# Attention over tiled heads: more probability tiles transposed by DMA, with the split and transposed buffers doubled and the value matmuls of those jobs issued later

A Trainium2 kernel in raw Bass, reviewed for correctness before it was run.

## The reference

~~~python
import numpy as np
import jax
import jax.numpy as jnp
def _softmax(x, axis=-1):
    return jax.nn.softmax(x, axis=axis)
def _gelu(x):
    return jax.nn.gelu(x, approximate=True)
def _silu(x):
    return jax.nn.silu(x)
def _sigmoid(x):
    return jax.nn.sigmoid(x)
def _layernorm(x, axis=-1, eps=1e-05):
    m = jnp.mean(x, axis=axis, keepdims=True)
    v = jnp.var(x, axis=axis, keepdims=True)
    return (x - m) / jnp.sqrt(v + eps)
def _scatter_add(tgt, idx, src, axis=0):
    return tgt.at[idx].add(src)
def _segment_sum(src, seg, n):
    return jax.ops.segment_sum(src, seg, n)
kernel_name = 'mk_xattn_ffn_d1_seqx_r2_16bc8c'
def setup_inputs(seed: int=0):
    np.random.seed(seed)
    _w = jnp.asarray
    def _rec_inputs():
        import jax
        import jax.numpy as jnp
        _rk = jax.random.key(seed)
        x = -0.0003929 + 0.9999 * jax.random.normal(jax.random.fold_in(_rk, 1), (4, 1024, 1024), jnp.float32)
        _lenS = 1024 - jax.random.randint(jax.random.fold_in(_rk, 7), (4,), 0, max(1, 1024 // 4) + 1, jnp.int32)
        _lenS2 = 1024 - jax.random.randint(jax.random.fold_in(_rk, 8), (4,), 0, max(1, 1024 // 4) + 1, jnp.int32)
        _ctx_2048P = jax.random.normal(jax.random.fold_in(_rk, 11), (4, 16, 1024), jnp.float32)
        _ctx_2048c = jax.random.dirichlet(jax.random.fold_in(_rk, 511), 0.3 * jnp.ones((16,), jnp.float32), (4, 1024))
        _ctx_2048t = jnp.einsum('bsk,bkd->bsd', _ctx_2048c, _ctx_2048P)
        _ctx_2048t = _ctx_2048t * jax.lax.rsqrt(jnp.mean(jnp.square(_ctx_2048t)) + 1e-12) * 0.953939
        ctx_2048 = 2.81802e-05 + 1.00001 * (_ctx_2048t + 0.3 * jax.random.normal(jax.random.fold_in(_rk, 611), (4, 1024, 1024), jnp.float32))
        return (x, ctx_2048)
    x, ctx_2048 = _rec_inputs()
    def _L0_xattn_setup():
        import jax, jax.numpy as jnp
        import numpy as np
        HIDDEN = 1024
        NUM_HEADS = 16
        HEAD_DIM = HIDDEN // NUM_HEADS
        CHUNK = 512
        SCALE = HEAD_DIM ** (-0.5)
        def _chunked_causal_attention(q, k, v):
            B, H, S, D = q.shape
            n_chunks = S // CHUNK
            kc = k.reshape(B, H, n_chunks, CHUNK, D).transpose(2, 0, 1, 3, 4)
            vc = v.reshape(B, H, n_chunks, CHUNK, D).transpose(2, 0, 1, 3, 4)
            j0s = jnp.arange(n_chunks) * CHUNK
            q_idx = jnp.arange(S)[:, None]
            k_off = jnp.arange(CHUNK)[None, :]
            out0 = jnp.zeros_like(q)
            m0 = jnp.full((B, H, S, 1), -jnp.inf, dtype=q.dtype)
            s0 = jnp.zeros((B, H, S, 1), dtype=q.dtype)
            def step(carry, inputs):
                out, m, s = carry
                kj, vj, j0 = inputs
                scores = jnp.einsum('bhqd,bhkd->bhqk', q, kj) * SCALE
                causal = j0 + k_off > q_idx
                scores = jnp.where(causal[None, None], -jnp.inf, scores)
                chunk_max = scores.max(axis=-1, keepdims=True)
                new_m = jnp.maximum(m, chunk_max)
                exp_old = jnp.exp(m - new_m)
                exp_c = jnp.exp(scores - new_m)
                new_s = s * exp_old + exp_c.sum(axis=-1, keepdims=True)
                out = out * (s / new_s) * exp_old + jnp.einsum('bhqk,bhkd->bhqd', exp_c / new_s, vj)
                return ((out, new_m, new_s), None)
            (out, _, _), _ = jax.lax.scan(step, (out0, m0, s0), (kc, vc, j0s))
            return out
        key = jax.random.key(seed)
        kq, kk, kv = jax.random.split(key, 3)
        B, S = (2, 2048)
        return {'query': jax.random.normal(kq, (B, S, HIDDEN), dtype=jnp.float32), 'key': jax.random.normal(kk, (B, S, HIDDEN), dtype=jnp.float32), 'value': jax.random.normal(kv, (B, S, HIDDEN), dtype=jnp.float32)}
    _L0_xattn_all = _L0_xattn_setup()
    _L0_xattn_in = {k: v for k, v in _L0_xattn_all.items() if k in ()}
    del _L0_xattn_all
    def _L0_ffn_setup():
        import jax, jax.numpy as jnp
        import numpy as np
        NBITS = 4
        OUT_F = 1024
        IN_F = 1024
        def _bit_ste(w, nbits):
            step = float(2 ** nbits - 1)
            w = jnp.clip(w, -1.0, 1.0)
            return jnp.round(jnp.abs(w) * step) / step * jnp.sign(w)
        key = jax.random.key(seed)
        ks = jax.random.split(key, 6)
        ex = np.arange(NBITS - 1, -1, -1)
        exps = jnp.asarray(2.0 ** ex / (2.0 ** NBITS - 1), dtype=jnp.float32)
        inp = {'input': jax.random.normal(ks[0], (8, 1024, IN_F), dtype=jnp.float32), 'pweight': jax.random.normal(ks[1], (OUT_F, IN_F, NBITS), dtype=jnp.float32), 'nweight': jax.random.normal(ks[2], (OUT_F, IN_F, NBITS), dtype=jnp.float32), 'exps': exps, 'bexps': exps, 'mask_weight': jnp.ones((NBITS,), dtype=jnp.float32), 'scale': jnp.array([0.05], dtype=jnp.float32), 'pbias': jax.random.uniform(ks[3], (OUT_F, NBITS), dtype=jnp.float32, minval=0.0, maxval=float(2 ** NBITS - 1)) // 1.0 % 2.0, 'nbias': jax.random.uniform(ks[4], (OUT_F, NBITS), dtype=jnp.float32, minval=0.0, maxval=float(2 ** NBITS - 1)) // 1.0 % 2.0, 'biasscale': jnp.array([0.05], dtype=jnp.float32)}
        return inp
    _L0_ffn_all = _L0_ffn_setup()
    _L0_ffn_in = {k: v for k, v in _L0_ffn_all.items() if k in ('pweight', 'nweight', 'exps', 'bexps', 'mask_weight', 'scale', 'pbias', 'nbias', 'biasscale')}
    del _L0_ffn_all
    return {'x': x, 'ctx_2048': ctx_2048, 'L0_ffn_pweight': _L0_ffn_in['pweight'], 'L0_ffn_nweight': _L0_ffn_in['nweight'], 'L0_ffn_exps': _L0_ffn_in['exps'], 'L0_ffn_bexps': _L0_ffn_in['bexps'], 'L0_ffn_mask_weight': _L0_ffn_in['mask_weight'], 'L0_ffn_scale': _L0_ffn_in['scale'], 'L0_ffn_pbias': _L0_ffn_in['pbias'], 'L0_ffn_nbias': _L0_ffn_in['nbias'], 'L0_ffn_biasscale': _L0_ffn_in['biasscale']}
def reference(x, ctx_2048, L0_ffn_pweight, L0_ffn_nweight, L0_ffn_exps, L0_ffn_bexps, L0_ffn_mask_weight, L0_ffn_scale, L0_ffn_pbias, L0_ffn_nbias, L0_ffn_biasscale):
    import jax
    import jax.numpy as jnp
    def _L0_xattn_ref(query, key, value):
        import jax, jax.numpy as jnp
        import numpy as np
        HIDDEN = 1024
        NUM_HEADS = 16
        HEAD_DIM = HIDDEN // NUM_HEADS
        CHUNK = 512
        SCALE = HEAD_DIM ** (-0.5)
        def _chunked_causal_attention(q, k, v):
            B, H, S, D = q.shape
            n_chunks = S // CHUNK
            kc = k.reshape(B, H, n_chunks, CHUNK, D).transpose(2, 0, 1, 3, 4)
            vc = v.reshape(B, H, n_chunks, CHUNK, D).transpose(2, 0, 1, 3, 4)
            j0s = jnp.arange(n_chunks) * CHUNK
            q_idx = jnp.arange(S)[:, None]
            k_off = jnp.arange(CHUNK)[None, :]
            out0 = jnp.zeros_like(q)
            m0 = jnp.full((B, H, S, 1), -jnp.inf, dtype=q.dtype)
            s0 = jnp.zeros((B, H, S, 1), dtype=q.dtype)
            def step(carry, inputs):
                out, m, s = carry
                kj, vj, j0 = inputs
                scores = jnp.einsum('bhqd,bhkd->bhqk', q, kj) * SCALE
                causal = j0 + k_off > q_idx
                scores = jnp.where(causal[None, None], -jnp.inf, scores)
                chunk_max = scores.max(axis=-1, keepdims=True)
                new_m = jnp.maximum(m, chunk_max)
                exp_old = jnp.exp(m - new_m)
                exp_c = jnp.exp(scores - new_m)
                new_s = s * exp_old + exp_c.sum(axis=-1, keepdims=True)
                out = out * (s / new_s) * exp_old + jnp.einsum('bhqk,bhkd->bhqd', exp_c / new_s, vj)
                return ((out, new_m, new_s), None)
            (out, _, _), _ = jax.lax.scan(step, (out0, m0, s0), (kc, vc, j0s))
            return out
        B, S, _ = query.shape
        q = query.reshape(B, S, NUM_HEADS, HEAD_DIM).transpose(0, 2, 1, 3)
        k = key.reshape(B, S, NUM_HEADS, HEAD_DIM).transpose(0, 2, 1, 3)
        v = value.reshape(B, S, NUM_HEADS, HEAD_DIM).transpose(0, 2, 1, 3)
        out = _chunked_causal_attention(q, k, v)
        return out.transpose(0, 2, 1, 3).reshape(B, S, HIDDEN)
    def _L0_ffn_ref(input, pweight, nweight, exps, bexps, mask_weight, scale, pbias, nbias, biasscale):
        import jax, jax.numpy as jnp
        import numpy as np
        NBITS = 4
        OUT_F = 1024
        IN_F = 1024
        def _bit_ste(w, nbits):
            step = float(2 ** nbits - 1)
            w = jnp.clip(w, -1.0, 1.0)
            return jnp.round(jnp.abs(w) * step) / step * jnp.sign(w)
        temp = 1.0
        mask = jax.nn.sigmoid(mask_weight)
        soft = jax.nn.sigmoid(temp * pweight) - jax.nn.sigmoid(temp * nweight)
        weight = jnp.einsum('oin,n->oi', soft, exps * mask) * scale[0]
        bias_raw = jnp.einsum('on,n->o', pbias - nbias, bexps)
        bias = _bit_ste(bias_raw, NBITS) * biasscale[0]
        return jnp.einsum('bsi,oi->bso', input, weight) + bias
    x = x + _L0_xattn_ref(_layernorm(x, axis=-1), ctx_2048, ctx_2048)
    x = x + _L0_ffn_ref(_layernorm(x, axis=-1), L0_ffn_pweight, L0_ffn_nweight, L0_ffn_exps, L0_ffn_bexps, L0_ffn_mask_weight, L0_ffn_scale, L0_ffn_pbias, L0_ffn_nbias, L0_ffn_biasscale)
    return x
_drawn_inputs = setup_inputs
def setup_inputs(seed=0):
    import zlib
    import numpy as np
    out = dict(_drawn_inputs(seed))
    spreads = {'L0_ffn_mask_weight': (1.0, 0.6)}
    factors = {'L0_ffn_bexps': 4.447, 'L0_ffn_pbias': 4.604, 'L0_ffn_nbias': 4.522}
    for name, (base, spread) in spreads.items():
        noise = np.random.default_rng([zlib.crc32(name.encode()), seed]).standard_normal(out[name].shape)
        drawn = base * np.exp(spread * noise) if base else spread * noise
        out[name] = jnp.asarray(drawn.astype(out[name].dtype))
    for name, factor in factors.items():
        out[name] = (out[name] * factor).astype(out[name].dtype)
    return out
~~~

## The kernel before

This version passed the check below.

Parts that the change does not touch are left out, as marked.

~~~python
import math
from contextlib import ExitStack
import concourse.bass as bass
from concourse import mybir
ALU = mybir.AluOpType
ACT = mybir.ActivationFunctionType
AX_X = mybir.AxisListType.X
F32 = mybir.dt.float32
F16 = mybir.dt.float16
BF16 = mybir.dt.bfloat16
P = 128
B, SEQ, DM = 4, 1024, 1024
NT = SEQ // P
TILES = B * NT
RING = 7
H, D = 16, 64
KT_N = DM // P
NBITS = 4
EPS = 1e-5
SCALE = D ** -0.5
P_SCALE = 1024.0
MASKED = -1e30
ROUND = 1.5 * 2 ** 23
GROUP = 4
GROUPS = H // GROUP
HPJ = [4, 4, 2, 2, 1, 1, 1, 1]
HEAD_STRIDE = [128, 256, 512, 512, 1024, 1024, 1024, 1024]
V_PLACES, K_PLACES = 10, 9
WCH = 256
CHUNKS = 32
UNITS = CHUNKS // 2
PAIRS = 6
class Job:
    def __init__(self, n, t, q, chunk0, turned):
        self.n, self.t, self.q = n, t, q
        self.i = t % NT
        self.heads = HPJ[self.i]
        self.head0 = q * self.heads
        self.keys = (self.i + 1) * P
        self.par = n % 2
        self.blocks = blocks = self.heads * (self.i + 1)
        self.d = turned if self.heads < 3 and t > 3 and q > 0 and q % 3 == 0 else None
        count = -(-blocks // 4) if self.d is None else 0
        size = -(-blocks // count) if count else 0
        self.chunks = [(chunk0 + c, range(size * c, min(size * c + size, blocks))) for c in range(count)]
        self.group = GROUPS * t + self.head0 // GROUP
        self.opens_group = self.head0 % GROUP == 0
        self.closes_group = (self.head0 + self.heads) % GROUP == 0
JOBS, FIRST = [], []
for _t in range(TILES):
    FIRST.append(len(JOBS))
    for _q in range(H // HPJ[_t % NT]):
        JOBS.append(Job(len(JOBS), _t, _q, sum(len(j.chunks) for j in JOBS), sum(j.d is not None for j in JOBS)))
FIRST.append(len(JOBS))
TURNED = [j for j in JOBS if j.d is not None]
LAST_OF_GROUP = [j.n for j in JOBS if j.closes_group]
def steps(t):
    return FIRST[t + 1] - FIRST[t]
def batch_end(t):
    return FIRST[(t // NT + 1) * NT]
def linear_plan(t):
    if t == 3:
        return [(0, 4, 4)]
    if t == 4:
        return [(1, 2, 14)]
    return [(t - 3, 0, steps(t))] if 4 < t < TILES else []
def y_plan(t):
    if t < 3 or t >= TILES:
        return []
    if t == 3:
        return [0, 1]
    return [t - 2] + ([t - 1] if t == TILES - 1 else [])
TAIL = TILES - 3
MATMULS = 2 * 3 * KT_N
def matmuls_at(t, s):
    out = []
    for k, s0, n in linear_plan(t):
        if s0 <= s < s0 + n:
            out.append((k, MATMULS * (s - s0) // n, MATMULS * (s - s0 + 1) // n))
    return out
Y_HI, Y_LO = {4: 0, 8: 0, 16: 0}, {4: 1, 8: 2, 16: 2}
C_HI, C_LO = {4: 1, 8: 2, 16: 4}, {4: 2, 8: 4, 16: 6}
Q_STEPS = {4: (0, 1, 2, 3), 8: (1, 2, 4, 6), 16: (3, 5, 8, 11)}
LOADS = {4: (2, 2), 8: (4, 4), 16: (9, 9)}
SWAP = {4: (0, 2), 8: (2, 6), 16: (6, 14)}
BIAS_JOBS = (4, 5)
BIAS = {4: 2, 8: 4, 16: 9}
Y_LATE = {1: (6, 7, 7), TILES - 2: (12, 13, 14)}
def q_at(t, s, part):
    return t + 2 < TILES and s == Q_STEPS[steps(t)][part]
def y_begun(t, s):
    late = [k for k in late_in(t) if Y_LATE[k][0] == s]
    return late + ([k for k in y_plan(t + 1) if k not in Y_LATE] if s == steps(t) - 1 else [])
def late_in(t):
    return [k for k in y_plan(t) if k in Y_LATE]
def y_at(t, s, part):
    return [k for k in y_plan(t)
            if s == (Y_LATE[k][part] if k in Y_LATE else (Y_HI, Y_LO)[part - 1][steps(t)])]
def turn_k_step(t):
    return 12 if steps(t) == 16 and t % NT < NT - 1 else steps(t) - 1
def low_on_pool(t):
    return t > 3 and steps(t) > 4
def by_dma(t):
    return (t + 1) // 2
def reached(eng, s, value):
    if value > 0:
        eng.wait_ge(s, value)
def build(nc, x, ctx_in, weights_in, exps, bexps, mask_weight, scale, pbias, nbias, biasscale, out):
    x_t = x.rearrange("b (i p) d -> (b i) p d", p=P)
    c_t = ctx_in.rearrange("b (i p) d -> (b i) p d", p=P)
    out_t = out.rearrange("b (i p) d -> (b i) p d", p=P)
    with ExitStack() as stack:
        def sb(name, shape, dt):
            return stack.enter_context(nc.sbuf_tensor(name, shape, dt))
        def sem(name):
            return stack.enter_context(nc.semaphore(name))
        wt = sb("wt", [P, 2, KT_N, DM], F16)
        v16 = sb("v16", [P, V_PLACES, H, 2 * D], F16)
        kt16 = sb("kt16", [P, K_PLACES, H, P], F16)
        ring = sb("ring", [P, RING, DM], F32)
        pd = sb("pd", [P, 2, 2 * 8 * P], F16)
        cin = sb("cin", [P, DM], F32)
        norm32 = sb("norm32", [P, DM], F32)
        q16 = sb("q16", [P, H, 2 * D], F16)
        qt = sb("qt", [P, 2, H, P], F16)
        qs = sb("qs", [P, H, P], F16)
        p32 = sb("p32", [P, 2, 8 * P], F32)
        pt = sb("pt", [P, 2, 2 * 8, P], F16)
        att = sb("att", [P, 2, GROUP, D], F32)
        y16 = sb("y16", [P, 2, KT_N, P], F16)
        yt = sb("yt", [P, 2, 2 * KT_N, P], F16)
        bias_row = sb("bias_row", [P, DM], F32)
        id32 = sb("id32", [P, P], F32)
        id16 = sb("id16", [P, P], F16)
        idb = sb("idb", [P, P], BF16)
        maskb = sb("maskb", [P, P], BF16)
        half_neg = sb("half_neg", [P, 1], F32)
        mx = sb("mx", [P, 2, GROUP], F32)
        rowsum = sb("rowsum", [P, 2, H], F32)
        rinv = sb("rinv", [P, 2, GROUP], F32)
        stats = sb("stats", [P, 2, 12], F32)
        mv = sb("mv", [P, 2, 2], F32)
        rstd = sb("rstd", [P, 2, 3], F32)
        small = sb("small", [P, 18], F32)
        bvec = sb("bvec", [P, 8], F32)
        p16 = pd[:, 0]
        ptd = pd[:, 1].rearrange("p (k c) -> p k c", c=P)
        def chunk_place(places):
            return places.bitcast(F32).rearrange("p (a n k) -> p a n k", a=2, n=NBITS)
        pairs = [chunk_place(v16[:, 8:10].rearrange("p a h c -> p (a h c)")),
                 chunk_place(kt16[:, 7:9].rearrange("p a h c -> p (a h c)")),
                 chunk_place(kt16[:, 5:7].rearrange("p a h c -> p (a h c)")),
                 chunk_place(v16[:, 6:8].rearrange("p a h c -> p (a h c)")),
                 chunk_place(pd[:, :, :].rearrange("p a c -> p (a c)")),
                 chunk_place(yt[:, :, :, :].rearrange("p a k c -> p (a k c)"))]
        coef_diag = ring[:, 6, 0:NBITS * P].rearrange("p (n q) -> p n q", n=NBITS)
        swapped = v16[:, 2]
        ones32 = y16[:, 0, 0:2, :].bitcast(F32).rearrange("p a b -> p (a b)")
        bits = y16[:, 1, 0, :].bitcast(F32).rearrange("p (a n) -> p a n", a=2)
        bdiag = kt16[:, 4].rearrange("p h c -> p (h c)").bitcast(F32).rearrange("p (j q) -> p j q", j=8)
        coef = small[:, 14:18]
        def weight_cols(part, u):
            half, k = divmod(u, KT_N)
            return wt[:, part, k, 2 * WCH * half:2 * WCH * (half + 1)]
        slot = stack.enter_context(nc.psum_tensor("slot", [P, 2, 1024], F32))
        ptb = stack.enter_context(nc.psum_tensor("ptb", [P, 2, 512], F32))
        obank = stack.enter_context(nc.psum_tensor("obank", [P, 4, P], F32))
        ffnb = stack.enter_context(nc.psum_tensor("ffnb", [P, 512], F32))
        oacc = obank[:, 0:2, :].rearrange("p a b -> p (a b)").rearrange("p (h d) -> p h d", d=D)
        first_kt = slot[:, 0, :].bitcast(F16).rearrange("p (h c) -> p h c", c=P)
        first_qt = slot[:, 1, :].bitcast(F16).rearrange("p (h c) -> p h c", c=P)
        first_qs = ptb[:, :, :].rearrange("p a b -> p (a b)").bitcast(F16).rearrange("p (h c) -> p h c", c=P)
        x_in = [sem(f"x_in{r}") for r in range(4)]
        c_in = sem("c_in")
# ... lines 175 to 181 left out
        s_done, mx_ready, p_done = sem("s_done"), sem("mx_ready"), sem("p_done")
        t_done, hi_done, lo_done, pv_done = sem("t_done"), sem("hi_done"), sem("lo_done"), sem("pv_done")
        p16_hi, p16_lo, pt_in = sem("p16_hi"), sem("p16_lo"), sem("pt_in")
        osb_done = sem("osb_done")
        rinv_ready, x1_ready = sem("rinv_ready"), sem("x1_ready")
# ... lines 187 to 198 left out
        def _(sp):
            def load_x(t):
                if t >= RING:
                    sp.wait_ge(out_done[(t - RING) % 4], 16 * ((t - RING) // 4 + 1))
                elif t >= 6:
                    sp.wait_ge(w_lo, UNITS)
                sp.dma_start(ring[:, t % RING, :], x_t[t]).then_inc(x_in[t % 4], 16)
            def load_c(t):
                reached(sp, c_lo, t)
                sp.dma_start(cin[:, :], c_t[t]).then_inc(c_in, 16)
            def load_w(w):
                reached(sp, w_summed, w - PAIRS + 1)
                sp.dma_start(pairs[w % PAIRS], weights_in[w]).then_inc(w_in[w % PAIRS], 16)
            def turn_k(t):
                sp.wait_ge(c_lo, t + 1)
                if t >= K_PLACES:
                    sp.wait_ge(s_done, batch_end(t - K_PLACES))
                elif t >= 5:
                    sp.wait_ge(w_lo, UNITS)
                sp.dma_start_transpose(kt16[:, t % K_PLACES], v16[:, t % V_PLACES]).then_inc(k_in[t % 2], 16)
            def turn_q(t):
                sp.wait_ge(q_lo, t + 1)
                if t >= 2:
                    sp.wait_ge(s_done, FIRST[t - 1])
                sp.dma_start_transpose(qt[:, t % 2], q16[:, :, :]).then_inc(q_in[t % 2], 16)
            def turn_p(j):
                sp.wait_ge(p16_lo, j.d + 1)
                if j.d > 0:
                    sp.wait_ge(pv_done, TURNED[j.d - 1].n + 1)
                sp.dma_start_transpose(ptd[:, 0:2 * j.blocks], p16[:, 0:2 * P * j.blocks]).then_inc(pt_in, 16)
            def swap_q(t, half):
                heads = slice(H // 2 * half, H // 2 * (half + 1))
                sp.wait_ge(q_in[t % 2], 16 * by_dma(t))
                if t > 0:
                    sp.wait_ge(s_done, FIRST[t - 1] + steps(t - 1) // 2 * (half + 1))
                sp.dma_start(qs[0:D, heads], qt[D:P, t % 2, heads]).then_inc(qs_in[half], 16)
                sp.dma_start(qs[D:P, heads], qt[0:D, t % 2, heads]).then_inc(qs_in[half], 16)
            def turn_y(k):
                sp.wait_ge(y_lo, k + 1)
                if k < 2:
                    sp.wait_ge(w_summed, CHUNKS)
                else:
                    sp.wait_ge(ffn_done, 2 * (k - 2) + 2)
                sp.dma_start_transpose(yt[:, k % 2], y16[:, :, :, :].rearrange("p a k c -> p (a k) c")
                                       ).then_inc(y_in[k % 2], 16)
            def store(k):
                sp.wait_ge(res_done, 2 * k + 2)
                sp.dma_start(out_t[k], ring[:, k % RING, :]).then_inc(out_done[k % 4], 16)
            load_x(0)
            load_c(0)
# ... lines 249 to 293 left out
            for r in range(4):
                sp.wait_ge(out_done[r], 16 * TILES // 4)
        @block.tensor
        def _(pe):
            def scores(j):
# ... lines 299 to 302 left out
                elif t > 0 and j.q in (0, steps(t) // 2):
                    pe.wait_ge(qs_in[0 if j.q == 0 else 1], 32 * t)
                if t > 0 and j.q == 0:
                    pe.wait_ge(k_in[t % 2], 16 * by_dma(t))
                place0 = t - i
                for hh in range(j.heads):
                    h, base = j.head0 + hh, hh * HEAD_STRIDE[i]
                    first = 0
                    while first <= i:
                        place = (place0 + first) % K_PLACES
                        end = min(i + 1, first // 4 * 4 + 4, first + K_PLACES - place)
                        dst = slot[:, j.par, base + first * P:base + end * P]
                        keys = kt16[:, place:place + end - first, h, :]
                        pe.matmul(dst, qt[:, t % 2, h, :], keys, start=True, stop=False, skip_group_check=True)
                        last = pe.matmul(dst, qs[:, h, :], keys, start=False, stop=end <= i,
                                         skip_group_check=True)
                        first = end
                    last = pe.matmul(slot[:, j.par, base + i * P:base + (i + 1) * P], idb[:, :], maskb[:, :],
                                     start=False, stop=True, skip_group_check=True)
                last.then_inc(s_done, 1)
            def transpose_p(j):
                if j.d is None:
                    pe.wait_ge(p_done, j.n + 1)
                for c, blocks in j.chunks:
                    reached(pe, lo_done, c - 1)
                    for at, k in enumerate(blocks):
                        last = pe.transpose(ptb[:, c % 2, at * P:(at + 1) * P], p32[:, j.par, k * P:(k + 1) * P],
                                            id32[:, :])
                    last.then_inc(t_done, 1)
            def values(j):
                if j.opens_group:
                    reached(pe, osb_done, j.group)
                if j.n + 1 in BIAS_JOBS:
                    pe.wait_ge(bias_out, j.n + 2 - BIAS_JOBS[0])
                if j.d is None:
                    pe.wait_ge(lo_done, j.chunks[-1][0] + 1)
                else:
                    pe.wait_ge(pt_in, 16 * (j.d + 1))
                turned = pt[:, j.par] if j.d is None else ptd
                for hh in range(j.heads):
                    h = j.head0 + hh
                    for blk in range(j.i + 1):
                        k = hh * (j.i + 1) + blk
                        v = v16[:, (j.t - j.i + blk) % V_PLACES, h]
                        dst = oacc[:, h % GROUP, :]
                        pe.matmul(dst, turned[:, k, :], v[:, 0:D], start=blk == 0, stop=False, skip_group_check=True)
                        pe.matmul(dst, turned[:, k, :], v[:, D:2 * D], start=False, stop=False,
                                  skip_group_check=True)
                        last = pe.matmul(dst, turned[:, j.blocks + k, :], v[:, 0:D], start=False, stop=blk == j.i,
                                         skip_group_check=True)
                last.then_inc(pv_done, 1)
            def linear(k, m0, m1, spare=None):
                for m in range(m0, m1):
                    half, r = divmod(m, 3 * KT_N)
                    term, kk = divmod(r, KT_N)
                    a, c = ((0, 0), (1, 0), (0, 1))[term]
                    if m == 0:
                        pe.wait_ge(y_in[k % 2], 16 * (k // 2 + 1))
                        if k == 0:
                            pe.wait_ge(w_lo, UNITS)
                    dst = ffnb[:, :] if spare is None or half == 0 else spare
                    if r == 0 and (spare is None or k > TAIL or half == 0):
                        reached(pe, res_done, 2 * k + half - (k > TAIL))
                    last = pe.matmul(dst, yt[:, k % 2, a * KT_N + kk, :], wt[:, c, kk, half * 512:half * 512 + 512],
                                     start=r == 0, stop=r == 3 * KT_N - 1)
                    if r == 3 * KT_N - 1:
                        last.then_inc(ffn_done, 1)
            def bias_part(r):
                pe.wait_ge(bias_step, 18)
                pe.wait_ge(osb_done, JOBS[BIAS_JOBS[r] - 2].group + 1)
                for k in range(4):
                    last = pe.matmul(obank[:, k, :], ones32[:, :], bdiag[:, 4 * r + k, :], start=True, stop=True)
                last.then_inc(bias_summed, 1)
            def weights(u):
                if u == 0:
                    pe.wait_ge(coef_step, NBITS)
                reached(pe, w_lo, u)
                for w in (2 * u, 2 * u + 1):
                    if w % 2:
                        pe.wait_ge(d_ready, u + 1)
                    else:
                        pe.wait_ge(w_sub, u + 1)
                    diff = pairs[w % PAIRS][:, 0]
# ... lines 386 to 391 left out
                for h in range(H):
                    last = pe.transpose(dst[:, h, :], src[:, h, :], id16[:, :])
                last.then_inc(first_turned, 1)
            pe.wait_ge(pool_const, 11)
            pe.wait_ge(c_lo, 1)
            first_transposes(first_kt, v16[:, 0])
            pe.wait_ge(q_lo, 1)
            first_transposes(first_qt, q16)
            pe.wait_ge(q_swapped, 2)
            first_transposes(first_qs, swapped)
            scores(JOBS[0])
            scores(JOBS[1])
            for j in JOBS:
                if j.n + 2 < len(JOBS):
                    scores(JOBS[j.n + 2])
                if j.n > 1:
                    values(JOBS[j.n - 2])
                transpose_p(j)
                if j.n < UNITS:
                    weights(j.n)
                if j.n in BIAS_JOBS:
                    bias_part(j.n - BIAS_JOBS[0])
                for k, m0, m1 in matmuls_at(j.t, j.q):
                    linear(k, m0, m1)
            values(JOBS[-2])
            values(JOBS[-1])
            pe.wait_ge(p_done, len(JOBS))
            for k in range(TAIL, TILES):
                linear(k, 0, MATMULS, slot[:, 0, 0:512])
        @block.scalar
        def _(act):
            def exponentials(j):
                act.wait_ge(mx_ready, j.n + 1)
                if j.n > 1 and JOBS[j.n - 2].d is not None:
                    act.wait_ge(p16_lo, JOBS[j.n - 2].d + 1)
                for hh in range(j.heads):
                    base = hh * HEAD_STRIDE[j.i]
                    last = nc.scalar.activation(
                        p32[:, j.par, hh * j.keys:(hh + 1) * j.keys], slot[:, j.par, base:base + j.keys],
                        ACT.Exp, bias=mx[:, j.par, hh:hh + 1], scale=1.0,
                        accum_out=rowsum[:, j.t % 2, j.head0 + hh:j.head0 + hh + 1])
                last.then_inc(p_done, 1)
                if j.d is not None:
                    act.wait_ge(p_done, j.n + 1)
                    reached(act, pt_in, 16 * j.d)
                    size = P * j.blocks
                    nc.scalar.activation(p16[:, 0:size], p32[:, j.par, 0:size], ACT.Copy, scale=P_SCALE
                                         ).then_inc(p16_hi, 1)
            def high_parts(j):
                reached(act, pv_done, j.n - 1)
                for c, blocks in j.chunks:
                    act.wait_ge(t_done, c + 1)
                    nc.scalar.activation(pt[:, j.par, blocks.start:blocks.stop, :],
                                         ptb[:, c % 2, 0:P * len(blocks)].rearrange("p (k c) -> p k c", c=P),
                                         ACT.Copy, scale=P_SCALE).then_inc(hi_done, 1)
            def q_split(t):
                act.wait_ge(q_norm, t + 1)
                if t == 1:
                    act.wait_ge(first_turned, 2)
                elif t > 1:
                    act.wait_ge(q_in[(t - 1) % 2], 16 * by_dma(t - 1))
                nc.scalar.copy(q16[:, :, 0:D], norm32[:, :].rearrange("p (h d) -> p h d", d=D)).then_inc(q_hi, 1)
            def c_split(t):
                act.wait_ge(c_in, 16 * (t + 1))
                if t >= V_PLACES:
                    act.wait_ge(pv_done, batch_end(t - V_PLACES))
                elif t >= 6:
                    act.wait_ge(w_lo, UNITS)
                nc.scalar.copy(v16[:, t % V_PLACES, :, 0:D], cin[:, :].rearrange("p (h d) -> p h d", d=D)
                               ).then_inc(c_hi, 1)
            def y_split(k):
                act.wait_ge(y_norm, k + 1)
                if k > 0:
                    act.wait_ge(y_in[(k - 1) % 2], 16 * ((k - 1) // 2 + 1))
                nc.scalar.copy(y16[:, 0, :, :], norm32[:, :].rearrange("p (k c) -> p k c", c=P)).then_inc(y_hi, 1)
            def bias_part(r):
                act.wait_ge(bias_summed, r + 1)
                nc.scalar.copy(bias_row[:, :].rearrange("p (q j) -> p j q", j=8)[:, 4 * r:4 * r + 4, :],
                               obank[:, :, :]).then_inc(bias_out, 1)
            def weights_high(u):
                act.wait_ge(w_summed, 2 * u + 2)
                nc.scalar.copy(weight_cols(0, u), ffnb[:, :]).then_inc(w_hi, 1)
            def chunk_tanh(w):
                act.wait_ge(w_in[w % PAIRS], 16 * (w // PAIRS + 1))
                place = pairs[w % PAIRS]
                nc.scalar.activation(place, place, ACT.Tanh, scale=0.5).then_inc(th_ready, 1)
            for at, src in ((0, exps), (4, bexps), (8, mask_weight), (12, scale), (13, biasscale)):
                n = src.shape[0]
# ... lines 480 to 484 left out
            q_split(0)
            act.wait_ge(first_turned, 1)
            nc.scalar.copy(kt16[:, 0], first_kt).then_inc(first_out, 1)
            act.wait_ge(first_turned, 3)
            nc.scalar.copy(qs[:, :, :], first_qs).then_inc(first_out, 1)
            act.wait_ge(small_in, 16 * 7)
            nc.scalar.activation(coef, small[:, 8:12], ACT.Tanh, scale=0.5).then_inc(coef_tanh, 1)
            chunk_tanh(0)
            c_split(1)
# ... lines 494 to 497 left out
            for j in JOBS:
# ... lines 499 to 510 left out
                for k in y_at(t, s, 1):
                    y_split(k)
                if s == C_HI[steps(t)] and t + 2 < TILES:
                    c_split(t + 2)
                if q_at(t, s, 2):
                    q_split(t + 2)
            for k in range(TILES - 1, TILES):
                y_split(k)
        @block.vector
        def _(dve):
            def maxima(j):
                dve.wait_ge(s_done, j.n + 1)
                src = slot[:, j.par, :].rearrange("p (h c) -> p h c", c=HEAD_STRIDE[j.i])
                nc.vector.tensor_reduce(mx[:, j.par, 0:j.heads], src[:, 0:j.heads, 0:j.keys], AX_X, ALU.max,
                                        negate=True).then_inc(mx_ready, 1)
            def low_parts(j):
                for c, blocks in j.chunks:
                    dve.wait_ge(hi_done, c + 1)
                    nc.vector.scalar_tensor_tensor(
                        pt[:, j.par, j.blocks + blocks.start:j.blocks + blocks.stop, :],
                        ptb[:, c % 2, 0:P * len(blocks)].rearrange("p (k c) -> p k c", c=P), P_SCALE,
                        pt[:, j.par, blocks.start:blocks.stop, :], ALU.mult, ALU.subtract).then_inc(lo_done, 1)
            def low_part_unturned(j):
                dve.wait_ge(p16_hi, j.d + 1)
                size = P * j.blocks
                nc.vector.scalar_tensor_tensor(p16[:, size:2 * size], p32[:, j.par, 0:size], P_SCALE,
                                               p16[:, 0:size], ALU.mult, ALU.subtract).then_inc(p16_lo, 1)
            def output(g):
                dve.wait_ge(p_done, LAST_OF_GROUP[g] + 1)
                h0 = GROUP * (g % GROUPS)
                nc.vector.reciprocal(rinv[:, g % 2, :], rowsum[:, g // GROUPS % 2, h0:h0 + GROUP]
                                     ).then_inc(rinv_ready, 1)
                dve.wait_ge(rinv_ready, g + 1)
                dve.wait_ge(pv_done, LAST_OF_GROUP[g] + 1)
                reached(dve, x1_ready, g - 1)
                nc.vector.scalar_tensor_tensor(att[:, g % 2], oacc, 1.0 / P_SCALE,
                                               rinv[:, g % 2, :].unsqueeze(2).to_broadcast([P, GROUP, D]),
                                               ALU.mult, ALU.mult).then_inc(osb_done, 1)
            def moments(k, t, src, s_stats, s_mv, s_rs):
                reached(dve, s_rs, 3 * t)
                for half in range(2):
                    nc.vector.bn_stats(stats[:, k, 6 * half:6 * half + 6], src[:, 512 * half:512 * half + 512]
                                       ).then_inc(s_stats, 1)
                dve.wait_ge(s_stats, 2 * t + 2)
                nc.vector.bn_aggr(mv[:, k, :], stats[:, k, :]).then_inc(s_mv, 1)
            def q_moments(t):
                dve.wait_ge(x_in[t % 4], 16 * (t // 4 + 1))
# ... lines 558 to 561 left out
            def q_split(t):
                dve.wait_ge(q_hi, t + 1)
                nc.vector.tensor_tensor(q16[:, :, D:2 * D], norm32[:, :].rearrange("p (h d) -> p h d", d=D),
                                        q16[:, :, 0:D], ALU.subtract).then_inc(q_lo, 1)
            def c_split(t):
                dve.wait_ge(c_hi, t + 1)
                v = v16[:, t % V_PLACES]
                nc.vector.tensor_tensor(v[:, :, D:2 * D], cin[:, :].rearrange("p (h d) -> p h d", d=D),
                                        v[:, :, 0:D], ALU.subtract).then_inc(c_lo, 1)
            def y_split(k):
                dve.wait_ge(y_hi, k + 1)
                nc.vector.tensor_tensor(y16[:, 1, :, :], norm32[:, :].rearrange("p (k c) -> p k c", c=P),
                                        y16[:, 0, :, :], ALU.subtract).then_inc(y_lo, 1)
            def result(k, half, spare=None):
                if half == 0:
                    dve.wait_ge(bias_added, k + 1)
                dve.wait_ge(ffn_done, 2 * k + half + 1)
                cols = ring[:, k % RING, 512 * half:512 * half + 512]
                src = ffnb[:, :] if spare is None or half == 0 else spare
                nc.vector.tensor_tensor(cols, src, cols, ALU.add).then_inc(res_done, 1)
            def first_difference(u):
                dve.wait_ge(th_ready, 2 * u + 1)
                place = pairs[2 * u % PAIRS]
                nc.vector.tensor_tensor(place[:, 0], place[:, 0], place[:, 1], ALU.subtract).then_inc(w_sub, 1)
            def weights_low(u):
                dve.wait_ge(w_hi, u + 1)
# ... lines 588 to 615 left out
            dve.wait_ge(q_hi, 1)
            nc.vector.tensor_copy(swapped[:, :, D:2 * D], q16[:, :, 0:D]).then_inc(q_swapped, 1)
            q_split(0)
            dve.wait_ge(q_lo, 1)
            nc.vector.tensor_copy(swapped[:, :, 0:D], q16[:, :, D:2 * D]).then_inc(q_swapped, 1)
            dve.wait_ge(first_turned, 2)
            nc.vector.tensor_copy(qt[:, 0], first_qt).then_inc(first_out, 1)
            q_moments(1)
            dve.wait_ge(coef_tanh, 1)
            bias_link(nc.vector.tensor_scalar(coef, coef, 0.5, 0.5, ALU.mult, ALU.add))
            bias_link(nc.vector.tensor_tensor(coef, coef, small[:, 0:4], ALU.mult))
            bias_link(nc.vector.tensor_scalar(coef, coef, small[:, 12:13], 0.5, ALU.mult, ALU.mult))
            dve.wait_ge(pool_const, 11)
            for n in range(NBITS):
                nc.vector.tensor_scalar(coef_diag[:, n, :], id32[:, :], coef[:, n:n + 1], None, ALU.mult
                                        ).then_inc(coef_step, 1)
            c_split(1)
            q_split(1)
            maxima(JOBS[0])
            maxima(JOBS[1])
            first_difference(0)
            for j in JOBS:
                t, s = j.t, j.q
                if 0 <= j.n - 1 < UNITS:
                    weights_low(j.n - 1)
                if j.n + 2 < len(JOBS):
                    maxima(JOBS[j.n + 2])
                if j.n + 1 < len(JOBS) and JOBS[j.n + 1].d is not None:
                    low_part_unturned(JOBS[j.n + 1])
                if j.n > 1 and JOBS[j.n - 2].closes_group:
                    output(JOBS[j.n - 2].group)
                low_parts(j)
                if j.n + 1 < UNITS:
                    first_difference(j.n + 1)
                if j.n == 1:
                    bias_vector()
                if j.n == 2:
                    bias_diagonals()
                if not low_on_pool(t):
                    for k in y_at(t, s, 2):
                        y_split(k)
                    if s == C_LO[steps(t)] and t + 2 < TILES:
                        c_split(t + 2)
                if q_at(t, s, 0):
                    q_moments(t + 2)
                if not low_on_pool(t) and q_at(t, s, 3):
                    q_split(t + 2)
                for k, m0, m1 in matmuls_at(t, s):
                    for half in range(2):
                        if m0 < MATMULS // 2 * (half + 1) <= m1:
                            result(k, half)
                for k in y_begun(t, s):
                    y_moments(k)
            output(GROUPS * TILES - 1)
            spare = slot[:, 0, 0:512]
            for k in range(TAIL, TILES):
                if TILES - 2 < k + 2 < TILES:
                    y_moments(k + 2)
                    y_split(k + 2)
                result(k, 0, spare)
                result(k, 1, spare)
        @block.gpsimd
        def _(pool):
            def deviation(k, t, s_mv, s_rs, factor):
                pool.wait_ge(s_mv, t + 1)
                nc.gpsimd.tensor_scalar(rstd[:, k, 0:1], mv[:, k, 1:2], EPS, factor, ALU.add, ALU.mult
                                        ).then_inc(s_rs, 1)
                pool.wait_ge(s_rs, 3 * t + 1)
                nc.gpsimd.tensor_tensor(rstd[:, k, 1:2], rstd[:, k, 0:1], half_neg[:, :], ALU.pow).then_inc(s_rs, 1)
                pool.wait_ge(s_rs, 3 * t + 2)
                nc.gpsimd.tensor_scalar(rstd[:, k, 2:3], mv[:, k, 0:1], rstd[:, k, 1:2], -1.0, ALU.mult, ALU.mult
                                        ).then_inc(s_rs, 1)
                pool.wait_ge(s_rs, 3 * t + 3)
            def normalise(k, src, done):
                nc.gpsimd.tensor_scalar(norm32[:, :], src, rstd[:, k, 1:2], rstd[:, k, 2:3], ALU.mult, ALU.add
                                        ).then_inc(done, 1)
            def q_prepare(t, y_before):
                deviation(0, t, q_mv, q_rs, 1.0 / SCALE ** 2)
                reached(pool, q_lo, t)
                reached(pool, y_lo, y_before)
                normalise(0, ring[:, t % RING, :], q_norm)
            def y_prepare(k, q_before):
                deviation(1, k, y_mv, y_rs, 1.0)
                reached(pool, y_lo, k)
                pool.wait_ge(q_lo, q_before)
                normalise(1, ring[:, k % RING, :], y_norm)
            def q_split(t):
                pool.wait_ge(q_hi, t + 1)
                nc.gpsimd.tensor_tensor(q16[:, :, D:2 * D], norm32[:, :].rearrange("p (h d) -> p h d", d=D),
                                        q16[:, :, 0:D], ALU.subtract).then_inc(q_lo, 1)
            def c_split(t):
                pool.wait_ge(c_hi, t + 1)
                v = v16[:, t % V_PLACES]
                nc.gpsimd.tensor_tensor(v[:, :, D:2 * D], cin[:, :].rearrange("p (h d) -> p h d", d=D),
                                        v[:, :, 0:D], ALU.subtract).then_inc(c_lo, 1)
            def y_split(k):
                pool.wait_ge(y_hi, k + 1)
                nc.gpsimd.tensor_tensor(y16[:, 1, :, :], norm32[:, :].rearrange("p (k c) -> p k c", c=P),
                                        y16[:, 0, :, :], ALU.subtract).then_inc(y_lo, 1)
            def add_bias(k):
                pool.wait_ge(y_norm, k + 1)
# ... lines 717 to 726 left out
            def difference(w):
                pool.wait_ge(th_ready, w + 1)
                place = pairs[w % PAIRS]
                nc.gpsimd.tensor_tensor(place[:, 0], place[:, 0], place[:, 1], ALU.subtract).then_inc(d_ready, 1)
            nc.gpsimd.memset(id32[:, :], 0.0).then_inc(pool_const, 1)
            nc.gpsimd.memset(idb[:, :], 0.0).then_inc(pool_const, 1)
# ... lines 733 to 776 left out
_INS = ['L0_ffn_exps', 'L0_ffn_bexps', 'L0_ffn_mask_weight', 'L0_ffn_scale', 'L0_ffn_pbias', 'L0_ffn_nbias',
        'L0_ffn_biasscale']
def kernel(**inputs):
# ... lines 780 to 784 left out
    def give(name, a):
        a = _np.ascontiguousarray(a)
        arrays[f"in_{name}_dram"] = a
        args.append(nc.dram_tensor(f"in_{name}_dram", a.shape, mybir.dt.from_np(a.dtype), kind="ExternalInput").ap())
# ... lines 789 to 795 left out
    args.append(nc.dram_tensor("out_0_dram", (B, SEQ, DM), F32, kind="ExternalOutput").ap())
# ... lines 797 to 800 left out
~~~

## The change

The change sends odd-numbered jobs of the longer tiles through the DMA transpose (all of them in one-head tiles, all but q=1 in two-head tiles), instead of every third job, which takes transposes off TensorE and PSUM evacuation off ScalarE and VectorE. To keep up, the fp16 split buffer `p16` gets two places and the transposed buffer `ptd` gets two, the second being `pt[:, 1]`, which these jobs leave idle. `used_before` works out which earlier job last used a transposed place, and SP waits for that job's value matmuls. TensorE issues a turned job's `values`, and VectorE its group's `output`, at the end of the iteration to hide DMA latency.

~~~diff
--- before.py
+++ after.py
@@ -38,9 +38,9 @@
         self.head0 = q * self.heads
         self.keys = (self.i + 1) * P
         self.par = n % 2
         self.blocks = blocks = self.heads * (self.i + 1)
-        self.d = turned if self.heads < 3 and t > 3 and q > 0 and q % 3 == 0 else None
+        self.d = turned if self.heads < 3 and t > 3 and q % 2 and q >= self.heads * 2 - 1 else None
         count = -(-blocks // 4) if self.d is None else 0
         size = -(-blocks // count) if count else 0
         self.chunks = [(chunk0 + c, range(size * c, min(size * c + size, blocks))) for c in range(count)]
         self.group = GROUPS * t + self.head0 // GROUP
@@ -52,8 +52,11 @@
     for _q in range(H // HPJ[_t % NT]):
         JOBS.append(Job(len(JOBS), _t, _q, sum(len(j.chunks) for j in JOBS), sum(j.d is not None for j in JOBS)))
 FIRST.append(len(JOBS))
 TURNED = [j for j in JOBS if j.d is not None]
+def used_before(j):
+    earlier = [k.n for k in JOBS[:j.n] if (k.d % 2 == j.d % 2 if k.d is not None else j.d % 2 and k.par)]
+    return earlier[-1] + 1 if earlier else 0
 LAST_OF_GROUP = [j.n for j in JOBS if j.closes_group]
 def steps(t):
     return FIRST[t + 1] - FIRST[t]
 def batch_end(t):
@@ -117,9 +120,9 @@
         wt = sb("wt", [P, 2, KT_N, DM], F16)
         v16 = sb("v16", [P, V_PLACES, H, 2 * D], F16)
         kt16 = sb("kt16", [P, K_PLACES, H, P], F16)
         ring = sb("ring", [P, RING, DM], F32)
-        pd = sb("pd", [P, 2, 2 * 8 * P], F16)
+        pd = sb("pd", [P, 3, 2 * 8 * P], F16)
         cin = sb("cin", [P, DM], F32)
         norm32 = sb("norm32", [P, DM], F32)
         q16 = sb("q16", [P, H, 2 * D], F16)
         qt = sb("qt", [P, 2, H, P], F16)
@@ -142,17 +145,17 @@
         mv = sb("mv", [P, 2, 2], F32)
         rstd = sb("rstd", [P, 2, 3], F32)
         small = sb("small", [P, 18], F32)
         bvec = sb("bvec", [P, 8], F32)
-        p16 = pd[:, 0]
-        ptd = pd[:, 1].rearrange("p (k c) -> p k c", c=P)
+        p16 = [pd[:, 0], pd[:, 1]]
+        ptd = [pd[:, 2].rearrange("p (k c) -> p k c", c=P), pt[:, 1]]
         def chunk_place(places):
             return places.bitcast(F32).rearrange("p (a n k) -> p a n k", a=2, n=NBITS)
         pairs = [chunk_place(v16[:, 8:10].rearrange("p a h c -> p (a h c)")),
                  chunk_place(kt16[:, 7:9].rearrange("p a h c -> p (a h c)")),
                  chunk_place(kt16[:, 5:7].rearrange("p a h c -> p (a h c)")),
                  chunk_place(v16[:, 6:8].rearrange("p a h c -> p (a h c)")),
-                 chunk_place(pd[:, :, :].rearrange("p a c -> p (a c)")),
+                 chunk_place(pd[:, 0:2, :].rearrange("p a c -> p (a c)")),
                  chunk_place(yt[:, :, :, :].rearrange("p a k c -> p (a k c)"))]
         coef_diag = ring[:, 6, 0:NBITS * P].rearrange("p (n q) -> p n q", n=NBITS)
         swapped = v16[:, 2]
         ones32 = y16[:, 0, 0:2, :].bitcast(F32).rearrange("p a b -> p (a b)")
@@ -222,11 +225,11 @@
                     sp.wait_ge(s_done, FIRST[t - 1])
                 sp.dma_start_transpose(qt[:, t % 2], q16[:, :, :]).then_inc(q_in[t % 2], 16)
             def turn_p(j):
                 sp.wait_ge(p16_lo, j.d + 1)
-                if j.d > 0:
-                    sp.wait_ge(pv_done, TURNED[j.d - 1].n + 1)
-                sp.dma_start_transpose(ptd[:, 0:2 * j.blocks], p16[:, 0:2 * P * j.blocks]).then_inc(pt_in, 16)
+                reached(sp, pv_done, used_before(j))
+                sp.dma_start_transpose(ptd[j.d % 2][:, 0:2 * j.blocks], p16[j.d % 2][:, 0:2 * P * j.blocks]
+                                       ).then_inc(pt_in, 16)
             def swap_q(t, half):
                 heads = slice(H // 2 * half, H // 2 * (half + 1))
                 sp.wait_ge(q_in[t % 2], 16 * by_dma(t))
                 if t > 0:
@@ -337,9 +340,9 @@
                 if j.d is None:
                     pe.wait_ge(lo_done, j.chunks[-1][0] + 1)
                 else:
                     pe.wait_ge(pt_in, 16 * (j.d + 1))
-                turned = pt[:, j.par] if j.d is None else ptd
+                turned = pt[:, j.par] if j.d is None else ptd[j.d % 2]
                 for hh in range(j.heads):
                     h = j.head0 + hh
                     for blk in range(j.i + 1):
                         k = hh * (j.i + 1) + blk
@@ -403,17 +406,19 @@
             scores(JOBS[1])
             for j in JOBS:
                 if j.n + 2 < len(JOBS):
                     scores(JOBS[j.n + 2])
-                if j.n > 1:
+                if j.n > 1 and JOBS[j.n - 2].d is None:
                     values(JOBS[j.n - 2])
                 transpose_p(j)
                 if j.n < UNITS:
                     weights(j.n)
                 if j.n in BIAS_JOBS:
                     bias_part(j.n - BIAS_JOBS[0])
                 for k, m0, m1 in matmuls_at(j.t, j.q):
                     linear(k, m0, m1)
+                if j.n > 1 and JOBS[j.n - 2].d is not None:
+                    values(JOBS[j.n - 2])
             values(JOBS[-2])
             values(JOBS[-1])
             pe.wait_ge(p_done, len(JOBS))
             for k in range(TAIL, TILES):
@@ -432,11 +437,11 @@
                         accum_out=rowsum[:, j.t % 2, j.head0 + hh:j.head0 + hh + 1])
                 last.then_inc(p_done, 1)
                 if j.d is not None:
                     act.wait_ge(p_done, j.n + 1)
-                    reached(act, pt_in, 16 * j.d)
+                    reached(act, pt_in, 16 * (j.d - 1))
                     size = P * j.blocks
-                    nc.scalar.activation(p16[:, 0:size], p32[:, j.par, 0:size], ACT.Copy, scale=P_SCALE
+                    nc.scalar.activation(p16[j.d % 2][:, 0:size], p32[:, j.par, 0:size], ACT.Copy, scale=P_SCALE
                                          ).then_inc(p16_hi, 1)
             def high_parts(j):
                 reached(act, pv_done, j.n - 1)
                 for c, blocks in j.chunks:
@@ -532,10 +537,11 @@
                         pt[:, j.par, blocks.start:blocks.stop, :], ALU.mult, ALU.subtract).then_inc(lo_done, 1)
             def low_part_unturned(j):
                 dve.wait_ge(p16_hi, j.d + 1)
                 size = P * j.blocks
-                nc.vector.scalar_tensor_tensor(p16[:, size:2 * size], p32[:, j.par, 0:size], P_SCALE,
-                                               p16[:, 0:size], ALU.mult, ALU.subtract).then_inc(p16_lo, 1)
+                split = p16[j.d % 2]
+                nc.vector.scalar_tensor_tensor(split[:, size:2 * size], p32[:, j.par, 0:size], P_SCALE,
+                                               split[:, 0:size], ALU.mult, ALU.subtract).then_inc(p16_lo, 1)
             def output(g):
                 dve.wait_ge(p_done, LAST_OF_GROUP[g] + 1)
                 h0 = GROUP * (g % GROUPS)
                 nc.vector.reciprocal(rinv[:, g % 2, :], rowsum[:, g // GROUPS % 2, h0:h0 + GROUP]
@@ -641,10 +647,11 @@
                 if j.n + 2 < len(JOBS):
                     maxima(JOBS[j.n + 2])
                 if j.n + 1 < len(JOBS) and JOBS[j.n + 1].d is not None:
                     low_part_unturned(JOBS[j.n + 1])
-                if j.n > 1 and JOBS[j.n - 2].closes_group:
-                    output(JOBS[j.n - 2].group)
+                ended = JOBS[j.n - 2] if j.n > 1 and JOBS[j.n - 2].closes_group else None
+                if ended is not None and ended.d is None:
+                    output(ended.group)
                 low_parts(j)
                 if j.n + 1 < UNITS:
                     first_difference(j.n + 1)
                 if j.n == 1:
@@ -665,8 +672,10 @@
                         if m0 < MATMULS // 2 * (half + 1) <= m1:
                             result(k, half)
                 for k in y_begun(t, s):
                     y_moments(k)
+                if ended is not None and ended.d is not None:
+                    output(ended.group)
             output(GROUPS * TILES - 1)
             spare = slot[:, 0, 0:512]
             for k in range(TAIL, TILES):
                 if TILES - 2 < k + 2 < TILES:
~~~

## The check

The check is the build for the chip, then a run in the instruction-level simulator with its race detector on. The run must end, and the outputs must be finite and agree with the reference within bounds. The ways it can end:

A. it passes
B. a data race: two accesses to the same memory (SBUF, PSUM or DRAM) that nothing orders, a PSUM bank conflict among them
C. a semaphore race: a wait that different increments can meet, or an increment or clear that is not ordered with a wait and can change what the wait sees
D. deadlock or hang: instructions wait on each other for ever, whether the build finds the cycle, the simulator stops, or the run times out
E. NaN or inf turns up in an output or on the way
F. wrong values: finite, but they differ from the reference by more than the check allows
G. a read of memory that was never written or still holds another tile's data, or an access out of bounds
H. the build refuses the kernel: no space, an operand or instruction that the hardware rules do not allow, or a check of the builder such as low-precision accumulation
I. the chip stops the program with an error

## The review, before the run

**Which jobs are turned.** Every `FIRST[t]` is even, so odd `q` means odd `n` and `par` 1. One-head tiles from t=4 turn q=1,3,…,15. Two-head tiles from t=10 turn q=3,5,7. Turned jobs are now two apart, where before they were at least three apart.

**`ptd` places.** Even `d` uses `pd[:, 2]` and odd `d` uses `pt[:, 1]`.
- `used_before` picks the last job with the same `d` parity, and for odd `d` also the last unturned `par` 1 job. `values` still runs in `n` order, so `pv_done >= n+1` means what it says.
- In the other direction, `high_parts` waits `reached(act, pv_done, j.n - 1)`, which covers a turned job that used `pt[:, 1]`. Safe.

**`p16` and `p32`.** DVE's low part waits `p16_hi`. The next exponentials into the same `p32` place wait `p16_lo`. Reuse of `p16[d % 2]` depends on `reached(act, pt_in, 16 * (j.d - 1))`, discussed below.

**Weight staging.** `pairs[4]` now covers `pd[:, 0:2]`, the same 8 KiB as before. It is finished by job 15, before the first turned job, n=25.

**Space.** `pd` grows by 4 KiB per partition. The visible SBUF tensors add up to about 212,700 bytes, against about 208 KiB. Tight, but it fits.

**Deadlock.** `high_parts(j)` needs `values(j-2)`, which may now follow `transpose_p(j)`.
- A job has at most 8 blocks, so at most two chunks. `reached(pe, lo_done, c - 1)` therefore reaches back only to earlier jobs, and no cycle forms.
- `linear` now precedes `values`, and `result` precedes the moved `output`, so the two engines agree in order.
- Group-opening jobs are never turned, so their `osb_done` wait comes one iteration after the moved `output`.
- `y_moments` needs only groups of an earlier tile.

**PSUM.** `obank` is guarded by `osb_done`/`pv_done` and `ffnb` by `ffn_done`/`res_done`, as before. Numerics are unchanged.

**`pt_in` deserves the least trust.** It is still one semaphore. Before, `turn_p` waited for the previous turned job's `values`, and `values` had itself waited for the previous DMA. Only one transpose was ever in flight on `pt_in`. That wait is gone.

Take tile 4, where `FIRST[4]` = 24:
- Job 25 has d=0 and job 27 has d=1.
- `turn_p(27)` waits `p16_lo >= 2` and `pv_done >= used_before = 24`, the last user being job 23.
- Its `p16` write on ACT waits `pt_in >= 0`, which is no wait.
- DVE runs `low_part_unturned(27)` in iteration 26. Nothing on that path needs DMA 0 to have completed.
- PE reaches `values(25)` only at the end of iteration 27, with `pe.wait_ge(pt_in, 16 * (j.d + 1))`, i.e. 16.

DMAs 0 and 1 can both be outstanding, and each adds 16 in pieces. The wait for 16 can be met by DMA 1's increments, or by a mix, while `pd[:, 2]` is still being written.

The same holds for job 29 (d=2). ACT waits `pt_in >= 16` before overwriting `pd[:, 0]`, which DMA 0 may still be reading. The pattern repeats through the one-head tiles.

Issuing both DMAs from SP does not order their completions. The Trainium skill's DMA page says completion is not FIFO per issuing engine and asks for one semaphore per in-flight slot. Other semaphores of the kernel keep to that: `q_in[t % 2]`, `k_in[t % 2]`, `y_in[k % 2]`, `w_in[w % PAIRS]`. Here the buffers were doubled and the semaphore was not. The race detector should object to these waits. The same gap could instead be reported as a data race on `pd`.

A 0.13, B 0.08, C 0.70, D 0.03, E 0.01, F 0.01, G 0.01, H 0.03, I 0.00

Forecast: C

## The result

The version failed with a semaphore race.

~~~text
SemaphoreRace: PE (I-2605) waits for semaphore $133 pt_in >= 16, which can be met by SP (I-195) (incremented it to 16) and also by SP (I-200) (incremented it to 32): on hardware the wait may pass after either.
~~~

## The repair

A later version passed the same check. Against the failing version:

~~~diff
--- before.py
+++ after.py
@@ -178,19 +178,20 @@
         q_in = [sem(f"q_in{r}") for r in range(2)]
         qs_in = [sem(f"qs_in{r}") for r in range(2)]
         k_in = [sem(f"k_in{r}") for r in range(2)]
         y_in = [sem(f"y_in{r}") for r in range(2)]
         w_in = [sem(f"w_in{r}") for r in range(PAIRS)]
         out_done = [sem(f"out_done{r}") for r in range(4)]
         small_in = sem("small_in")
         s_done, mx_ready, p_done = sem("s_done"), sem("mx_ready"), sem("p_done")
         t_done, hi_done, lo_done, pv_done = sem("t_done"), sem("hi_done"), sem("lo_done"), sem("pv_done")
-        p16_hi, p16_lo, pt_in = sem("p16_hi"), sem("p16_lo"), sem("pt_in")
+        p16_hi, p16_lo = sem("p16_hi"), sem("p16_lo")
+        pt_in = [sem(f"pt_in{r}") for r in range(2)]
         osb_done = sem("osb_done")
         rinv_ready, x1_ready = sem("rinv_ready"), sem("x1_ready")
         q_stats, q_mv, q_rs, q_norm, q_hi, q_lo = (sem("q_" + n) for n in ("stats", "mv", "rs", "norm", "hi", "lo"))
         y_stats, y_mv, y_rs, y_norm, y_hi, y_lo = (sem("y_" + n) for n in ("stats", "mv", "rs", "norm", "hi", "lo"))
         c_hi, c_lo = sem("c_hi"), sem("c_lo")
         bias_added, ffn_done, res_done = sem("bias_added"), sem("ffn_done"), sem("res_done")
         th_ready, d_ready, w_sub, w_summed, w_hi, w_lo = (
             sem("w_" + n) for n in ("tanh", "diff", "sub", "summed", "hi", "lo"))
         pool_const, coef_tanh, coef_step, bias_step = (
@@ -222,19 +223,19 @@
             def turn_q(t):
                 sp.wait_ge(q_lo, t + 1)
                 if t >= 2:
                     sp.wait_ge(s_done, FIRST[t - 1])
                 sp.dma_start_transpose(qt[:, t % 2], q16[:, :, :]).then_inc(q_in[t % 2], 16)
             def turn_p(j):
                 sp.wait_ge(p16_lo, j.d + 1)
                 reached(sp, pv_done, used_before(j))
                 sp.dma_start_transpose(ptd[j.d % 2][:, 0:2 * j.blocks], p16[j.d % 2][:, 0:2 * P * j.blocks]
-                                       ).then_inc(pt_in, 16)
+                                       ).then_inc(pt_in[j.d % 2], 16)
             def swap_q(t, half):
                 heads = slice(H // 2 * half, H // 2 * (half + 1))
                 sp.wait_ge(q_in[t % 2], 16 * by_dma(t))
                 if t > 0:
                     sp.wait_ge(s_done, FIRST[t - 1] + steps(t - 1) // 2 * (half + 1))
                 sp.dma_start(qs[0:D, heads], qt[D:P, t % 2, heads]).then_inc(qs_in[half], 16)
                 sp.dma_start(qs[D:P, heads], qt[0:D, t % 2, heads]).then_inc(qs_in[half], 16)
             def turn_y(k):
                 sp.wait_ge(y_lo, k + 1)
@@ -334,19 +335,19 @@
                     last.then_inc(t_done, 1)
             def values(j):
                 if j.opens_group:
                     reached(pe, osb_done, j.group)
                 if j.n + 1 in BIAS_JOBS:
                     pe.wait_ge(bias_out, j.n + 2 - BIAS_JOBS[0])
                 if j.d is None:
                     pe.wait_ge(lo_done, j.chunks[-1][0] + 1)
                 else:
-                    pe.wait_ge(pt_in, 16 * (j.d + 1))
+                    pe.wait_ge(pt_in[j.d % 2], 16 * (j.d // 2 + 1))
                 turned = pt[:, j.par] if j.d is None else ptd[j.d % 2]
                 for hh in range(j.heads):
                     h = j.head0 + hh
                     for blk in range(j.i + 1):
                         k = hh * (j.i + 1) + blk
                         v = v16[:, (j.t - j.i + blk) % V_PLACES, h]
                         dst = oacc[:, h % GROUP, :]
                         pe.matmul(dst, turned[:, k, :], v[:, 0:D], start=blk == 0, stop=False, skip_group_check=True)
                         pe.matmul(dst, turned[:, k, :], v[:, D:2 * D], start=False, stop=False,
@@ -432,19 +433,19 @@
                 for hh in range(j.heads):
                     base = hh * HEAD_STRIDE[j.i]
                     last = nc.scalar.activation(
                         p32[:, j.par, hh * j.keys:(hh + 1) * j.keys], slot[:, j.par, base:base + j.keys],
                         ACT.Exp, bias=mx[:, j.par, hh:hh + 1], scale=1.0,
                         accum_out=rowsum[:, j.t % 2, j.head0 + hh:j.head0 + hh + 1])
                 last.then_inc(p_done, 1)
                 if j.d is not None:
                     act.wait_ge(p_done, j.n + 1)
-                    reached(act, pt_in, 16 * (j.d - 1))
+                    reached(act, pt_in[j.d % 2], 16 * (j.d // 2))
                     size = P * j.blocks
                     nc.scalar.activation(p16[j.d % 2][:, 0:size], p32[:, j.par, 0:size], ACT.Copy, scale=P_SCALE
                                          ).then_inc(p16_hi, 1)
             def high_parts(j):
                 reached(act, pv_done, j.n - 1)
                 for c, blocks in j.chunks:
                     act.wait_ge(t_done, c + 1)
                     nc.scalar.activation(pt[:, j.par, blocks.start:blocks.stop, :],
                                          ptb[:, c % 2, 0:P * len(blocks)].rearrange("p (k c) -> p k c", c=P),
~~~

## Why

The fault is that two DMA transposes can be in flight on the one semaphore `pt_in`, while waits on it are meant to single out one of them.

**What held it before.** `turn_p` had `sp.wait_ge(pv_done, TURNED[j.d - 1].n + 1)`. So SP issued transpose d only after the value matmuls of turned job d-1. Those matmuls had themselves waited for `pt_in >= 16 * d`. Only one transpose on `pt_in` was outstanding at a time, and each multiple of 16 belonged to one DMA. ACT's old wait, `reached(act, pt_in, 16 * j.d)`, held the same order a second time: transpose d needs `p16_lo`, which needs `p16_hi`, which ACT raised only after transpose d-1 had completed.

**What the change removed.** The wait became `reached(sp, pv_done, used_before(j))`. It protects the destination place, and neighbouring turned jobs now use different places. The wait on ACT was also loosened, from `16 * j.d` to `16 * (j.d - 1)`. By reading, either old wait alone would have kept the transposes apart, so both had to go for two to overlap. Both transposes still ended in `.then_inc(pt_in, 16)`.

**The order of events.** Tiles 0 and 1 have 4 jobs each and tiles 2 and 3 have 8 each, so `FIRST[4]` is 24. The first turned jobs are n=25 (d=0) and n=27 (d=1).

- `turn_p` for job 27 waits for `p16_lo >= 2` and for `pv_done >= 24`, because the last earlier user of `pt[:, 1]` is job 23.
- ACT's write of `p16[1]` for job 27 has a `pt_in` target of 16 * 0, so `reached` emits no wait.
- The split of job 27 goes through its scores, maxima, exponentials and `low_part_unturned`. None of these needs the transpose of job 25 to have landed.
- PE calls `values` for job 25 only at the end of iteration 27, with `pe.wait_ge(pt_in, 16 * (j.d + 1))`, which is 16.

SP may therefore have issued both transposes before that wait passes. This is the message: PE waits for `pt_in >= 16`, and the two candidates raise it to 16 and to 32. On PE only d=0 gives the value 16, and the increment to 32 is the second transpose, d=1.

**The repair.** `pt_in` becomes two semaphores, and transpose d increments `pt_in[j.d % 2]`. PE waits for `16 * (j.d // 2 + 1)` on the same one. ACT waits for `16 * (j.d // 2)`, which is the completion of transpose d-2, the last reader of `p16[j.d % 2]`.

This is a cure. `used_before` makes transpose d+2 wait for the values of job d, and those values waited on the same semaphore. Each semaphore therefore has one transpose in flight, and each threshold names one DMA. The declaration, the increment, the PE wait and the ACT wait belong together. Splitting `p16_hi, p16_lo` onto their own declaration line has no effect of its own.

**Not involved.** The larger `pd`, the moved `values` and `output` calls, and the new choice of turned jobs stand unchanged in the passing version. The late `values` call moves PE's wait later, but by reading, an earlier call would not order transpose 1 after PE's wait (not run).

**Not settled.** The tool reports one wait. ACT's wait of 16 for job 29 (d=2) looks ambiguous in the same way, but no run shows it reported. Restoring either old wait, `pv_done` in `turn_p` or `16 * j.d` on ACT, should also remove the race, at the price of the overlap (not run).

## On a chip

It can do harm on a chip: PE could pass its wait on increments from the second transpose and multiply part of `pd[:, 2]` before the first has landed, giving wrong sums with no error. This rests on the Trainium skill's page "DMA: Bandwidth & Descriptors", which says a DMA's 16 increments arrive in pieces and reports stale reads on trn2 when two DMAs in flight shared a semaphore. Nothing shown measures how often this kernel would lose that race.

## The review in hindsight

The review was right, and in the form the tool reported. The deciding step was to ask what the removed line had been doing besides guarding the destination place: "Only one transpose was ever in flight on `pt_in`. That wait is gone."

It then put numbers on the first pair: jobs 25 and 27, `used_before = 24`, an ACT target of 0, and a PE wait of 16. It also checked that nothing on the path to the second transpose depended on the first one completing. The tool names exactly that wait, with 16 and 32 as the two values.

Comparing with `q_in[t % 2]`, `k_in[t % 2]` and `y_in[k % 2]` pointed at the repair that was made. It also listed ACT's wait for job 29, which the repair changes too, though no run shows that wait reported.

The review named B as the other form the same gap could take, since it lets PE read `pd[:, 2]` too early. It gave C 0.70 and B 0.08, less than the 0.13 for a pass, because it expected the detector to object to the waits themselves.

## What to carry to other kernels

When a buffer filled by DMA is doubled so that two transfers can overlap, check that its completion semaphore is doubled too. The Trainium skill's DMA page asks for one semaphore per in-flight slot, because two DMAs in flight can fill each other's count.

When a wait is replaced by a weaker one, list everything the old wait ordered. Here the old waits on SP and on ACT each guarded a buffer and each also kept a single transfer in flight on the shared semaphore.

After splitting a semaphore by parity, recount every threshold, and confirm that reuse of each place still waits for a consumer that waited on that same semaphore.
